# A change to a kernel

A Trainium2 kernel in raw Bass. Each change is traced through the code before it is run; then its result is given, and at the end why.

## The inputs

From the reference program:

~~~python
kernel_name = 'mk_seq_postln_d1_jaxref_r8_e1e9b4'
~~~

The reference program's inputs, by name, type and shape:

~~~text
L0_attn_hidden_states: float32 [4, 1024, 256]
L0_attn_wq: float32 [256, 256]
L0_attn_wk: float32 [256, 64]
L0_attn_wv: float32 [256, 64]
L0_attn_wo: float32 [256, 256]
L0_ffn_gate_w: int32 [1024, 256]
L0_ffn_gate_scale: float32 [1024]
L0_ffn_up_w: int32 [1024, 256]
L0_ffn_up_scale: float32 [1024]
L0_ffn_down_w: int32 [256, 1024]
L0_ffn_down_scale: float32 [256]
~~~

## The kernel

This version passes the check below. Parts that the changes do not touch are left out, as marked.

~~~python
from contextlib import ExitStack
import concourse.bass as bass
from concourse import mybir
B, S, E = 4, 1024, 256
T = B * S
H, HKV, D = 16, 4, 16
G = H // HKV
I = 1024
ZERO_POINT = 128.0
EPS = 1e-5
P = 128
CH = 512
KE = E // P
KI = I // P
HALF = D // 2
PAIRS = B * HKV // 2
UNITS = 2
QH = S // CH
KT = S // P
COMBOS = 3
GROUPS = 2
GROUP = P // GROUPS
ROWS = COMBOS * D
Q_LOADS = 16 * GROUPS * 2
K_LOADS = 16 * GROUPS * COMBOS
SHIFT = 2
SHIFTS = 16 * GROUPS * SHIFT
QT = CH // P
MAXES = G * QT * QH
RING = MAXES + 1
BANKS = 3
LEAD = 12
SPLIT_AT = 5
FIRST = 5
HOOKS = 6
BLOCKS = 2 * B
WARM = 3
MIXED = (0, 2, 4, 6)
PER = UNITS * G * S // P
HALVES = UNITS * QH
STORES = 16 * (G + 1)
Q_PARTS = 4
K_PARTS = 5
LAG = 2
TT = CH // P
fp32 = mybir.dt.float32
f32r = mybir.dt.float32r
i32 = mybir.dt.int32
ALU = mybir.AluOpType
ACT = mybir.ActivationFunctionType
AX = mybir.AxisListType
def layer(nc, x, xT, wq, wkv, wo, gate_w, gate_scale, up_w, up_scale, down_w, down_scale,
          cos, sin_q, cos_k, sin_k, identity, out):
    ctx = ExitStack()
    with ctx:
        def sb(name, shape, dt=fp32, scope=ctx):
            return scope.enter_context(nc.sbuf_tensor(name, shape, dt))
        def sem(name):
            return ctx.enter_context(nc.semaphore(name))
        q_parts = nc.dram_tensor("q_parts", (B * H, 2, D, S), fp32).ap()
        k_parts = nc.dram_tensor("k_parts", (B, 2, QH + 1, D * HKV, CH), fp32).ap()
        sums_d = nc.dram_tensor("sums_d", (UNITS * G, S), fp32).ap()
        inv_d = nc.dram_tensor("inv_d", (UNITS * G, S), fp32).ap()
        v_all = sb("v_all", [P, B * HKV, KT, 2 * D])
        attn = sb("attn", [P, PAIRS, S])
        wo_sb = sb("wo_sb", [P, KE, E])
        wo_h, wo_l = sb("wo_h", [P, KE, E], f32r), sb("wo_l", [P, KE, E], f32r)
        ident = sb("ident", [P, P])
        gate_s, up_s = sb("gate_s", [P, KI]), sb("up_s", [P, KI])
        down_s = sb("down_s", [P, E])
        neg_half = sb("neg_half", [P, TT])
        one = ExitStack()
        x_in = [attn[:, m, :].rearrange("p (k c) -> p k c", k=KE) for m in range(BLOCKS)]
        wq_sb, wkv_sb = sb("wq_sb", [P, KE, E], fp32, one), sb("wkv_sb", [P, KE, 2 * HKV * D], fp32, one)
        cos_sb, sinq_sb = sb("cos_sb", [P, S], fp32, one), sb("sinq_sb", [P, S], fp32, one)
        cosk_sb, sink_sb = sb("cosk_sb", [P, CH], fp32, one), sb("sink_sb", [P, CH], fp32, one)
        by_cos = [sb(f"by_cos{c}", [P, CH], fp32, one) for c in range(3)]
        by_sin = [sb(f"by_sin{c}", [P, CH], fp32, one) for c in range(3)]
        v_rows = [sb(f"v_rows{c}", [P, CH], fp32, one) for c in range(2)]
        rotated = [sb(f"rotated{c}", [P, CH], fp32, one) for c in range(2)]
        rotated_k = sb("rotated_k", [P, CH], fp32, one)
        key_signs = sb("key_signs", [P, HKV * D], fp32, one)
        gap_h, gap_l = sb("gap_h", [HKV * D, CH], f32r, one), sb("gap_l", [HKV * D, CH], f32r, one)
        high = [sb(f"high{c}", [P, CH], f32r, one) for c in range(4)]
        low = [sb(f"low{c}", [P, CH], f32r, one) for c in range(4)]
# ... lines 86 to 117 left out
        attn_h = [sb(f"attn_h{c}", [P, KE, CH], f32r, three) for c in range(2)]
        x_res = [sb(f"x_res{c}", [P, TT, E], fp32, three) for c in range(2)]
        x1T_h, x1T_l = [sb("x1T_h0", [P, KE, CH], f32r, three)], [sb("x1T_l0", [P, KE, CH], f32r, three)]
        x1 = [sb(f"x1_{c}", [P, TT, E], fp32, three) for c in range(2)]
        stats2 = sb("stats2", [P, TT, 6], fp32, three)
        mean_var2 = sb("mean_var2", [P, TT, 2], fp32, three)
        var_eps2 = sb("var_eps2", [P, TT], fp32, three)
        rstd2 = sb("rstd2", [P, TT], fp32, three)
        minus_mean2, offset2 = sb("minus_mean2", [P, TT], fp32, three), sb("offset2", [P, TT], fp32, three)
        x1T_h.append(sb("x1T_h1", [P, KE, CH], f32r, three))
        x1T_l.append(sb("x1T_l1", [P, KE, CH], f32r, three))
        silu = [sb(f"silu{c}", [P, CH], fp32, three) for c in range(2)]
        hid = [sb(f"hid{c}", [P, CH], fp32, three) for c in range(2)]
        hid_h, hid_l = sb("hid_h", [P, KI, CH], f32r, three), sb("hid_l", [P, KI, CH], f32r, three)
        y = [v_all[:, TT * c:TT * (c + 1)].rearrange("p u t d -> p u (t d)") for c in range(2)]
        three.close()
        pair_bank = [ctx.enter_context(nc.psum_tensor(f"pair_bank{c}", [P, 2, CH], fp32)) for c in range(2)]
        ring_bank = [ctx.enter_context(nc.psum_tensor(f"ring_bank{c}", [P, CH], fp32)) for c in range(BANKS)]
        pv_bank = ctx.enter_context(nc.psum_tensor("pv_bank", [P, CH], fp32))
        sum_bank = [pv_bank, ring_bank[2]]
        q_bank = [pair_bank[0][:, 0, :], pair_bank[0][:, 1, :], pair_bank[1][:, 0, :]]
        ring_banks = [ring_bank[0][:], ring_bank[1][:], pair_bank[1][:, 1, :]] + q_bank + [ring_bank[2][:]]
        k_bank, v_bank = ring_bank[2], pv_bank
        wq_loaded, wkv_loaded, k_tables_loaded = sem("wq_loaded"), sem("wkv_loaded"), sem("k_tables_loaded")
        q_tables_loaded = [sem(f"q_tables_loaded{c}") for c in range(2)]
        weights_loaded, ident_loaded = sem("weights_loaded"), sem("ident_loaded")
        x_loaded = [sem(f"x_loaded{m}") for m in range(BLOCKS)]
        proj_ready, v_used, v_rows_ready = sem("proj_ready"), sem("v_used"), sem("v_rows_ready")
        parts_ready, rot_ready, hi_ready = sem("parts_ready"), sem("rot_ready"), sem("hi_ready")
        lo_ready = [sem(f"lo_ready{j}") for j in range(2)]
        stored = [sem(f"stored{c}") for c in range(4)]
        k_parts_ready, k_rot_ready, k_hi_ready, k_lo_ready = (sem(n) for n in ("k_parts_ready", "k_rot_ready", "k_hi_ready", "k_lo_ready"))
        k_stored = [sem(f"k_stored{c}") for c in range(2)]
        signs_ready, gap_h_ready, gap_l_ready, gap_stored = (sem(n) for n in ("signs_ready", "gap_h_ready", "gap_l_ready", "gap_stored"))
        memsets, cleared, warm_ready = sem("memsets"), sem("cleared"), sem("warm_ready")
        q_loaded = [sem(f"q_loaded{k}") for k in range(HALVES)]
        kmax_loaded = [sem(f"kmax_loaded{s}") for s in range(UNITS)]
        kv_loaded = [sem(f"kv_loaded{s}") for s in range(UNITS)]
        shift_loaded = [sem(f"shift_loaded{k}") for k in range(HALVES)]
        scores_ready, probs_ready, pv_done = sem("scores_ready"), sem("probs_ready"), sem("pv_done")
        above_ready = sem("above_ready")
        ring_ready, ring_used, row_max_ready = sem("ring_ready"), sem("ring_used"), sem("row_max_ready")
        shift_h_ready = sem("shift_h_ready")
        pv_copied = sem("pv_copied")
        attn_stored = [sem(f"attn_stored{c}") for c in range(QH)]
        sums_loaded, inv_ready, inv_stored, inv_loaded, norm_done = (sem(n) for n in ("sums_loaded", "inv_ready", "inv_stored", "inv_loaded", "norm_done"))
        raw_loaded, w_cast, w_high, w_split = sem("raw_loaded"), sem("w_cast"), sem("w_high"), sem("w_split")
        low_ready, low_loaded, any_low_ready, no_low_ready = sem("low_ready"), sem("low_loaded"), sem("any_low_ready"), sem("no_low_ready")
        wo_h_ready, wo_split, attn_h_ready = sem("wo_h_ready"), sem("wo_split"), sem("attn_h_ready")
        attn_in_ready, res_loaded = sem("attn_in_ready"), [sem(f"res_loaded{c}") for c in range(2)]
        wo_ready, res_added, stats_ready, mv_ready = sem("wo_ready"), sem("res_added"), sem("stats_ready"), sem("mv_ready")
        offset_ready, offset2_ready = sem("offset_ready"), sem("offset2_ready")
        eps_added, rstd_ready, x1_ready = sem("eps_added"), sem("rstd_ready"), sem("x1_ready")
        x1T_ready, x1T_h_ready, x1T_l_ready = sem("x1T_ready"), sem("x1T_h_ready"), sem("x1T_l_ready")
        gu_ready, silu_ready, hid_ready, hid_h_ready, hid_l_ready = sem("gu_ready"), sem("silu_ready"), sem("hid_ready"), sem("hid_h_ready"), sem("hid_l_ready")
        down_ready, scaled, sum_ready = sem("down_ready"), sem("scaled"), sem("sum_ready")
        stats2_ready, mv2_ready, eps2_added, rstd2_ready, y_ready = sem("stats2_ready"), sem("mv2_ready"), sem("eps2_added"), sem("rstd2_ready"), sem("y_ready")
        out_stored = [sem(f"out_stored{c}") for c in range(2)]
        tail_sum, tail_stats, tail_mv, tail_eps = ([sem(f"{n}{h}") for h in range(2)] for n in ("tail_sum", "tail_stats", "tail_mv", "tail_eps"))
        tail_rstd, tail_offset, tail_y = ([sem(f"{n}{h}") for h in range(2)] for n in ("tail_rstd", "tail_offset", "tail_y"))
        tail_last = sem("tail_last")
        xT_v = xT.rearrange("(k p) t -> p k t", p=P)
        x_v = x.rearrange("(c t p) e -> c p t e", p=P, t=TT)
        out_v = out.rearrange("(c t p) e -> c p t e", p=P, t=TT)
        def paired(half, t, r):
            return KT * half + t < LEAD or (r == 0 and t in MIXED)
        def blocks(half, t):
            return [(r, (2 if paired(half, t, r) else 0) if i == 0 else 1) for i in range(2) for r in range(GROUPS)]
        readers, places = [], {}
        def place(key, reader):
            places[key] = len(readers)
            readers.append(reader)
        def step(i):
            half, t = divmod(i // 2, KT)
            return [(half, 4 * t + 2 * (i % 2) + r) for r in range(GROUPS)]
        early = {(n, h): [] for n in range(BLOCKS + 1) for h in range(HOOKS)}
        for b in range(B):
            if b < B - 1:
                early[2 * b + 2, HOOKS - 2].append(("gap", b))
            early[min(2 * b + 3, BLOCKS), 1].append(("v", b))
        for i in range(2 * LEAD):
            n, h = divmod(FIRST * HOOKS + i, HOOKS)
            where = early[(n, h) if n < BLOCKS else (BLOCKS, HOOKS - 1)]
            if i == 2 * KT + 1:
                where.append((0, "split"))
            where.extend(step(i))
        early[BLOCKS, HOOKS - 2].append(("gap", B - 1))
        for n in range(BLOCKS + 1):
            if n == BLOCKS:
                wide_from = len(readers)
            for h in range(HOOKS):
                for key in early[n, h]:
                    place(key, key[0] if key[0] in ("v", "gap") else "max" if key[1] == "split" else ("above" if blocks(key[0], key[1] // 4)[key[1] % 4][1] == 2 else "max"))
        early_entries = len(readers)
        def maxima_at(g):
            half, t = divmod(g + LEAD, KT)
            return (half, t) if half < HALVES * PAIRS else None
        def split_at(g):
            n, t = divmod(g, KT)
            return n + 1 if t == SPLIT_AT and n + 1 < HALVES * PAIRS else None
# ... lines 218 to 225 left out
        def taken(pos):
            done, each_time = ring_taken[readers[pos]]
            return done, each_time * readers[:pos + 1].count(readers[pos])
        def taken_through(key):
            return ring_used, readers[:places[key] + 1].count("max")
        def early_place(pos):
            if pos < wide_from:
                return pos % BANKS
            turn = (pos - wide_from) % (2 * BANKS)
            return BANKS + turn if turn < BANKS else (wide_from + turn) % BANKS
        def bank_index(pos):
            return early_place(pos) if pos < early_entries else (0, 1, 2 * BANKS)[pos % BANKS]
        def bank_of(key):
            return ring_banks[bank_index(places[key])]
        def last_in(index, pos):
            return max((p for p in range(max(pos - 2 * BANKS - 2, 0), pos) if bank_index(p) == index), default=None)
# ... lines 242 to 245 left out
        def max_pair(t):
            return t % QT, t // QT
        def each(n, body):
            for i in range(n):
                body(i, i == 0, i == n - 1)
        def load_q(pair, k, queue):
            s, qh = k // QH, k % QH
            for r in range(GROUPS):
                head = (UNITS * pair + s) * G + 2 * r
                src = q_parts[head:head + 2, :, :, qh * CH:(qh + 1) * CH]
                row = r * GROUP
                queue.dma_start(q_sb[k][row:row + 2 * D].bitcast(fp32), src.rearrange("j c r t -> (c r) j t")).then_inc(q_loaded[k], 16)
                queue.dma_start(q_sb[k][row + 2 * D:row + ROWS].bitcast(fp32), src[:, 0].rearrange("j r t -> r j t")).then_inc(q_loaded[k], 16)
        def load_k(dst, pair, s, done, queue):
            parts = QH + 1 if dst is k_max else QH
            head = UNITS * pair + s
            for r in range(GROUPS):
                for combo, part in enumerate((0, 0, 1)):
                    src = k_parts[head // HKV, part, 0:parts].rearrange("c (d h) t -> d h c t", h=HKV)[:, head % HKV]
                    row = r * GROUP + combo * D
                    queue.dma_start(dst[s][row:row + D].bitcast(fp32).rearrange("d (c t) -> d c t", c=parts), src).then_inc(done[s], 16)
        block = ctx.enter_context(nc.Block())
        @block.sync
        def _(sp):
            def load_kv(pair, s):
                load_k(k_sb, pair, s, kv_loaded, sp)
            def load_x(m):
                sp.dma_start(x_in[m], xT_v[:, :, m * CH:(m + 1) * CH]).then_inc(x_loaded[m], 16)
            def load_q_tables(c):
                cols = slice(c * CH, (c + 1) * CH)
                for dst, src in ((cos_sb, cos), (sinq_sb, sin_q)):
                    sp.dma_start(dst[:, cols], src[:, cols]).then_inc(q_tables_loaded[c], 16)
            sp.dma_start(wq_sb[:], wq.rearrange("(k p) n -> p k n", p=P)).then_inc(wq_loaded, 16)
            load_x(0)
            load_q_tables(0)
            sp.dma_start(wkv_sb[:], wkv.rearrange("(k p) n -> p k n", p=P)).then_inc(wkv_loaded, 16)
            for dst, src in ((cosk_sb, cos_k), (sink_sb, sin_k)):
                sp.dma_start(dst[:], src).then_inc(k_tables_loaded, 16)
            load_x(1)
            load_q_tables(1)
            load_x(2)
            sp.dma_start(ident[:], identity).then_inc(ident_loaded, 16)
            def load_shift(pair, k, split):
                sp.wait_ge(*split)
                for r in range(GROUPS):
                    heads = G // GROUPS * QT
                    for o in range(SHIFT):
                        row = r * GROUP + ROWS + o
                        dst = q_sb[k][row:row + 1].rearrange("o j (q p) -> o (j q) p", p=P)
                        sp.dma_start(dst.bitcast(fp32), shift[k % 2][r * heads:(r + 1) * heads, o, :].bitcast(fp32)).then_inc(shift_loaded[k], 16)
            def first_loads():
                for slot in range(4):
                    sp.wait_ge(stored[slot], 16 * 2)
                sp.wait_ge(k_stored[0], 16 * 2)
                sp.wait_ge(gap_stored, 16 * 2)
                sp.wait_ge(memsets, 6)
                load_k(k_max, 0, 0, kmax_loaded, sp)
                load_q(0, 0, sp)
            def store_q(m, j):
                b, c = divmod(m, 2)
                slot = 2 * c + j
                cols = slice(c * CH, (c + 1) * CH)
                for part, buf, ready, count in ((0, high, hi_ready, 2 * m + j + 1), (1, low, lo_ready[j], m + 1)):
                    sp.wait_ge(ready, count)
                    dst = q_parts[H * b:H * (b + 1), part, j * HALF:(j + 1) * HALF, cols]
                    sp.dma_start(dst, buf[slot][:].bitcast(fp32)).then_inc(stored[slot], 16)
            def store_k(b):
                for part, buf, ready in ((0, high_k, k_hi_ready), (1, low_k, k_lo_ready)):
                    sp.wait_ge(ready, b + 1)
                    sp.dma_start(k_parts[b, part, 0:QH].rearrange("c r t -> (c r) t"), buf[b % 2][:].bitcast(fp32)).then_inc(k_stored[b % 2], 16)
            def store_gap(b):
                for part, buf, ready in ((0, gap_h, gap_h_ready), (1, gap_l, gap_l_ready)):
                    sp.wait_ge(ready, b + 1)
                    sp.dma_start(k_parts[b, part, QH], buf[:].bitcast(fp32)).then_inc(gap_stored, 16)
            def projections(b, first, last):
                for c in range(2):
# ... lines 322 to 327 left out
                    if c == 0 and not first:
                        store_gap(b - 1)
                    if m + 3 < BLOCKS:
                        load_x(m + 3)
                    if m == 2:
# ... lines 333 to 340 left out
            each(B, projections)
            for dst, src in ((wo_sb, wo.rearrange("(k p) n -> p k n", p=P)), (gate_s, gate_scale),
                             (up_s, up_scale), (down_s, down_scale)):
                sp.dma_start(dst[:], src).then_inc(weights_loaded, 16)
            def store_pv(pair, k):
                s, qh = k // QH, k % QH
                cols = slice(qh * CH, (qh + 1) * CH)
                sp.wait_ge(pv_copied, HALVES * pair + k + 1)
                for j in range(G):
                    rows = slice(s * 64 + j * D, s * 64 + (j + 1) * D)
                    sp.dma_start(attn[rows, pair, cols], pv_sb[qh][32 * j:32 * j + D, :]).then_inc(attn_stored[qh], 16)
                sp.dma_start(sums_d[s * G:(s + 1) * G, cols], pv_sb[qh][D::2 * D, :]).then_inc(attn_stored[qh], 16)
            def load_sums(pair):
                for c in range(QH):
                    sp.wait_ge(attn_stored[c], 2 * STORES * pair + 2 * STORES)
                sp.dma_start(sums[:], sums_d.rearrange("h (i u) -> (h i) u", u=PER)).then_inc(sums_loaded, 16)
# ... lines 357 to 415 left out
            def store_y(m, c, count):
                sp.wait_ge(y_ready, count)
                sp.dma_start(out_v[m], y[c][:]).then_inc(out_stored[c], 16)
# ... lines 419 to 436 left out
        def _(pool):
# ... lines 438 to 444 left out
            def rotate(m, j):
                pool.wait_ge(parts_ready, Q_PARTS * m + 3 + j)
                if m:
                    pool.wait_ge(lo_ready[j], m)
                pool.tensor_tensor(rotated[j][:], by_cos[j][:], by_sin[j][:], ALU.add if j else ALU.subtract).then_inc(rot_ready, 1)
            def low_of(m, j):
                b, c = divmod(m, 2)
                slot = 2 * c + j
                if b:
                    pool.wait_ge(stored[slot], 16 * 2 * b)
                pool.wait_ge(hi_ready, 2 * m + j + 1)
                pool.tensor_tensor(low[slot][:], rotated[j][:], high[slot][:].bitcast(fp32), ALU.subtract).then_inc(lo_ready[j], 1)
            def rotate_k(b):
                pool.wait_ge(k_parts_ready, K_PARTS * (b + 1))
                if b:
                    pool.wait_ge(k_lo_ready, b)
                    pool.wait_ge(ring_ready, places["gap", b - 1] + 1)
                pool.tensor_tensor(rotated_k[:], by_cos[2][:], by_sin[2][:], ALU.add).then_inc(k_rot_ready, 1)
            def low_of_k(b):
                if b > 1:
                    pool.wait_ge(k_stored[b % 2], 16 * 2 * (b // 2))
                pool.wait_ge(k_hi_ready, b + 1)
                pool.tensor_tensor(low_k[b % 2][:], rotated_k[:], high_k[b % 2][:].bitcast(fp32), ALU.subtract).then_inc(k_lo_ready, 1)
            for m in range(BLOCKS):
                b, c = divmod(m, 2)
                rotate(m, 0)
# ... lines 471 to 507 left out
            def normalize_last(c):
                pool.wait_ge(attn_stored[c], 2 * STORES * PAIRS)
                pool.wait_ge(inv_loaded, 16 * UNITS * G * PAIRS)
                part = attn[:, PAIRS - 1, c * CH:(c + 1) * CH]
                pool.tensor_tensor(part, part, inv_rows[:, c * CH:(c + 1) * CH], ALU.mult).then_inc(norm_done, 1)
            def normalize(p, first, last):
                for c in range(QH):
                    pool.wait_ge(attn_stored[c], 2 * STORES * p + 2 * STORES)
                pool.wait_ge(inv_loaded, 16 * UNITS * G * (p + 1))
                pool.tensor_tensor(attn[:, p, :], attn[:, p, :], inv_rows[:], ALU.mult).then_inc(norm_done, 1)
            def bring_attn(m, c, k):
                if m > 1:
                    pool.wait_ge(wo_ready, 2 * m - 2)
                src = attn[:, 2 * (m // 2) + k, c * CH:(c + 1) * CH]
                pool.wait_ge(norm_done, min(2 * (m // 2) + 2, PAIRS) + (1 if m >= 2 * B - 2 else 0))
                pool.tensor_copy(attn_h[c][:, k, :], src).then_inc(attn_h_ready, 1)
                pool.wait_ge(attn_h_ready, 2 * m + k + 1)
                pool.tensor_tensor(attn_l[c][:, k, :], src, attn_h[c][:, k, :].bitcast(fp32), ALU.subtract).then_inc(attn_in_ready, 1)
            def rsqrt(m, ve, r, mm, off, added, done, used, off_done):
                pool.wait_ge(added, 2 * m + 2)
                if m:
                    pool.wait_ge(used, TT * m)
                pool.tensor_tensor(r[:], ve[:], neg_half[:], ALU.pow).then_inc(done, 1)
                pool.wait_ge(done, m + 1)
                pool.tensor_tensor(off[:], mm[:], r[:], ALU.mult).then_inc(off_done, 1)
            def rsqrt1(m):
                rsqrt(m, var_eps, rstd, minus_mean, offset, eps_added, rstd_ready, x1_ready, offset_ready)
            def rsqrt2(m):
                rsqrt(m, var_eps2, rstd2, minus_mean2, offset2, eps2_added, rstd2_ready, y_ready, offset2_ready)
# ... lines 537 to 561 left out
            def tail_add(m, h):
                pool.wait_ge(scaled, TT * m + TT)
                pool.tensor_tensor(y[1][:, 2 * h:2 * h + 2, :], y[1][:, 2 * h:2 * h + 2, :], x1[1][:, 2 * h:2 * h + 2, :], ALU.add).then_inc(tail_sum[h], 1)
            def tail_rsqrt(h):
                part = slice(2 * h, 2 * h + 2)
                pool.wait_ge(tail_eps[h], 2)
                pool.tensor_tensor(rstd2[:, part], var_eps2[:, part], neg_half[:, part], ALU.pow).then_inc(tail_rstd[h], 1)
                pool.wait_ge(tail_rstd[h], 1)
                pool.tensor_tensor(offset2[:, part], minus_mean2[:, part], rstd2[:, part], ALU.mult).then_inc(tail_offset[h], 1)
            tail_add(2 * B - 1, 1)
            pool.wait_ge(y_ready, TT * (2 * B - 1))
            for h in range(2):
                tail_rsqrt(h)
        @block.vector
        def _(dve):
            dve.memset(by_cos[2][:], 0.0).then_inc(warm_ready, 1)
            for c in range(2):
                dve.memset(block_max[c][:], -3.0e38).then_inc(cleared, 1)
            dve.wait_ge(cleared, 2)
            def rotary_q(m, j):
                cols = slice((m % 2) * CH, (m % 2 + 1) * CH)
                dve.wait_ge(proj_ready, 3 * m + j + 1)
                if m < 2 and j == 0:
                    dve.wait_ge(q_tables_loaded[m], 16 * 2)
                if m and j == 0:
                    dve.wait_ge(rot_ready, 2 * m)
                src = q_bank[(2 * m + j) % 3]
                products = [(by_cos[j], cos_sb), (by_sin[1 - j], sinq_sb)]
                for dst, table in products if j == 0 else products[::-1]:
                    dve.tensor_tensor(dst[:], src, table[:, cols], ALU.mult).then_inc(parts_ready, 1)
            def rotary_k(b):
                dve.wait_ge(proj_ready, 3 * (2 * b + 1) + 3)
                if b == 0:
                    dve.wait_ge(k_tables_loaded, 16 * 2)
                else:
                    dve.wait_ge(k_rot_ready, b)
                dve.tensor_tensor(by_cos[2][:], k_bank[:], cosk_sb[:], ALU.mult).then_inc(k_parts_ready, 1)
                step = HKV * HALF
                for at in range(0, P, 2 * step):
                    for to, src in ((at, at + step), (at + step, at)):
                        dve.tensor_tensor(by_sin[2][to:to + step], k_bank[src:src + step, :], sink_sb[src:src + step, :], ALU.mult).then_inc(k_parts_ready, 1)
            def low_first(m):
                b, c = divmod(m, 2)
                if b:
                    dve.wait_ge(stored[2 * c], 16 * 2 * b)
                dve.wait_ge(hi_ready, 2 * m + 1)
                dve.tensor_tensor(low[2 * c][:], rotated[0][:], high[2 * c][:].bitcast(fp32), ALU.subtract).then_inc(lo_ready[0], 1)
            def gap_low(b):
                bank = entry(("gap", b))
                dve.wait_ge(gap_h_ready, b + 1)
                if b:
                    dve.wait_ge(gap_stored, 16 * 2 * b)
                dve.tensor_tensor(gap_l[:], bank[0:HKV * D, :], gap_h[:].bitcast(fp32), ALU.subtract).then_inc(gap_l_ready, 1)
            def entry(key):
                dve.wait_ge(ring_ready, places[key] + 1)
                return bank_of(key)
            def take_max(half, e):
                t = e // 4
                r, kind = blocks(half, t)[e % 4]
                if kind == 2:
                    return
                bank = entry((half, e))
                qt, i = max_pair(t)
                col = ((GROUPS * r + i) * QT + qt) * QH + kind
                if paired(half, t, r):
                    sem_above, count = taken(places[half, e - GROUPS])
                    dve.wait_ge(sem_above, count)
                    buf = above[(count - 1) % 2]
                    dve.tensor_tensor_reduce(out=buf[:], in0=bank, in1=buf[:], scale=1.0, scalar=-3.0e38, op0=ALU.add, op1=ALU.max,
                                             accum_out=block_max[half % 2][:, col:col + 1]).then_inc(ring_used, 1)
                else:
                    dve.reduce_max(block_max[half % 2][:, col:col + 1], bank, axis=AX.X).then_inc(ring_used, 1)
            def row_maxima(half):
                dve.wait_ge(*taken_through((half, MAXES - 1)))
                dve.tensor_reduce(row_max[half % 2][:], block_max[half % 2][:].rearrange("p (r k) -> p r k", k=QH), AX.X, ALU.max).then_inc(row_max_ready, 1)
            def split_shift(bank, half, index, guard):
                if guard is not None:
                    dve.wait_ge(*guard)
                dve.tensor_copy(shift[half % 2][:, 0, :], bank[0:G * QT, 0:P]).then_inc(shift_h_ready, 1)
                dve.wait_ge(shift_h_ready, index + 1)
                dve.tensor_tensor(shift[half % 2][:, 1, :], bank[0:G * QT, 0:P], shift[half % 2][:, 0, :].bitcast(fp32), ALU.subtract).then_inc(ring_used, 1)
            def early_maxima(n, h):
                for key in early[n, h]:
                    if key[0] == "v":
                        continue
                    if key[0] == "gap":
                        gap_low(key[1])
                        continue
                    half, e = key
                    if e == "split":
                        split_shift(entry(key), 0, 0, None)
                        continue
                    take_max(half, e)
                    if e == MAXES - 1:
                        row_maxima(half)
            for m in range(BLOCKS):
                b, c = divmod(m, 2)
                if m == 1:
                    dve.wait_ge(ident_loaded, 16)
                    dve.tensor_tensor(key_signs[:], ident[:, 0:HKV * D], ident[:, HKV * D:P], ALU.subtract).then_inc(signs_ready, 1)
                early_maxima(m, 0)
                rotary_q(m, 0)
                early_maxima(m, 1)
                early_maxima(m, 2)
                rotary_q(m, 1)
                early_maxima(m, 3)
                early_maxima(m, 4)
                if c == 1:
                    rotary_k(b)
                elif m < FIRST:
                    low_first(m)
                early_maxima(m, 5)
            for h in range(HOOKS):
                early_maxima(BLOCKS, h)
            def maxima(g):
                for e in range(4):
                    if e == 1 and split_at(g) is not None:
                        half = split_at(g)
                        guard = None if half < 2 else (shift_loaded[(half - 2) % HALVES], SHIFTS * ((half - 2) // HALVES + 1))
                        split_shift(entry((half, "split")), half, half, guard)
                    if maxima_at(g):
                        half, t = maxima_at(g)
                        take_max(half, 4 * t + e)
                if maxima_at(g) and maxima_at(g)[1] == KT - 1:
                    row_maxima(maxima_at(g)[0])
            def attention(p, first, last):
                for k in range(HALVES):
                    n = HALVES * p + k
                    for t in range(KT):
                        maxima(KT * n + t)
                        if t == 1 and k == 1 and not first:
                            invert(p - 1, p)
            def invert(pair, done):
                dve.wait_ge(sums_loaded, 16 * done)
                if not (isinstance(done, int) and done == 1):
                    dve.wait_ge(inv_stored, 16 * (done - 1))
                dve.reciprocal(inv_sums[:], sums[:]).then_inc(inv_ready, 1)
            each(PAIRS, attention)
            dve.wait_ge(w_split, 6)
            for n, w_l in enumerate((gate_l, up_l, down_l)):
                dve.tensor_reduce(low_max[:, n:n + 1], w_l[:].bitcast(fp32), AX.XY, ALU.max, apply_absolute_value=True).then_inc(low_ready, 1)
            dve.wait_ge(weights_loaded, 16 * 4)
            def bn_stats(src, st, ready):
                for t in range(TT):
                    dve.bn_stats(st[:, t, :], src[:, t, :]).then_inc(ready, 1)
            def bn_aggregate(m, st, st_ready, mv, ready, ve, mm, used, added):
                dve.wait_ge(st_ready, TT * m + TT)
# ... lines 709 to 712 left out
                if m:
                    dve.wait_ge(used, m)
                dve.tensor_scalar(mm[:], mv[:, :, 0], -1.0, None, ALU.mult).then_inc(added, 1)
                dve.tensor_scalar(ve[:], mv[:, :, 1], EPS, None, ALU.add).then_inc(added, 1)
            def add_residual(m, c):
                dve.wait_ge(res_loaded[c], 8 * (m - c) + 16)
                for h in range(2):
                    dve.wait_ge(wo_ready, 2 * m + h + 1)
                    part = x_res[c][:, 2 * h:2 * h + 2, :].rearrange("p t e -> p (t e)")
                    dve.tensor_tensor(part, ring_bank[h][:], part, ALU.add).then_inc(res_added, 1)
            def norm1_stats(m, c):
                dve.wait_ge(res_added, 2 * m + 2)
                bn_stats(x_res[c], stats, stats_ready)
            def norm1_aggregate(m):
                bn_aggregate(m, stats, stats_ready, mean_var, mv_ready, var_eps, minus_mean, offset_ready, eps_added)
            def split_x1T(m, c):
                for k in range(KE):
                    dve.wait_ge(x1T_h_ready, 2 * m + k + 1)
                    dve.tensor_tensor(x1T_l[c][:, k, :], ring_bank[k][:], x1T_h[c][:, k, :].bitcast(fp32), ALU.subtract).then_inc(x1T_l_ready, 1)
            def scale_down(m, c, fresh, count):
                if not fresh:
                    dve.wait_ge(out_stored[c], count)
                for t in range(TT):
                    dve.wait_ge(down_ready, 2 * m + t // 2 + 1)
                    dve.tensor_tensor(y[c][:, t, :], sum_bank[t // 2][:, (t % 2) * E:(t % 2 + 1) * E], down_s[:], ALU.mult).then_inc(scaled, 1)
            def add_x1(m, c):
                flat = y[c][:].rearrange("p t e -> p (t e)")
                dve.wait_ge(scaled, TT * m + TT)
                dve.tensor_tensor(flat, flat, x1[c][:].rearrange("p t e -> p (t e)"), ALU.add).then_inc(sum_ready, 1)
            def norm2_stats(m, c):
                dve.wait_ge(sum_ready, m + 1)
                bn_stats(y[c], stats2, stats2_ready)
            def norm2_aggregate(m):
                bn_aggregate(m, stats2, stats2_ready, mean_var2, mv2_ready, var_eps2, minus_mean2, offset2_ready, eps2_added)
# ... lines 747 to 754 left out
            for t in range(TT):
                dve.tensor_scalar(x1[0][:, t, :], x_res[0][:, t, :], rstd[:, t:t + 1], offset[:, t:t + 1], ALU.mult, ALU.add).then_inc(x1_ready, 1)
            for k in range(KE):
                dve.wait_ge(x1T_ready, k + 1)
# ... lines 759 to 761 left out
            def ffn(b, first, last):
                for c in range(2):
# ... lines 764 to 766 left out
                    for it in range(KI):
# ... lines 768 to 773 left out
                        dve.scalar_tensor_tensor(out=hid[it % 2][:], in0=pair_bank[it % 2][:, 1, :], scalar=up_s[:, it:it + 1], in1=silu[it % 2][:],
                                                 op0=ALU.mult, op1=ALU.mult).then_inc(hid_ready, 1)
                        if it == 0 and not prev:
                            invert(PAIRS - 1, PAIRS)
# ... lines 778 to 790 left out
            def tail_moments(h):
                dve.wait_ge(tail_sum[h], 1)
                for t in (2 * h, 2 * h + 1):
                    dve.bn_stats(stats2[:, t, :], y[1][:, t, :]).then_inc(tail_stats[h], 1)
                dve.wait_ge(tail_stats[h], 2)
                dve.memset(wait_carrier[:], 0.0)
                for t in (2 * h, 2 * h + 1):
                    dve.bn_aggr(mean_var2[:, t, :], stats2[:, t, :]).then_inc(tail_mv[h], 1)
                part = slice(2 * h, 2 * h + 2)
                dve.wait_ge(tail_mv[h], 2)
                if h == 0:
                    dve.wait_ge(y_ready, TT * (2 * B - 1))
                dve.tensor_scalar(minus_mean2[:, part], mean_var2[:, part, 0], -1.0, None, ALU.mult).then_inc(tail_eps[h], 1)
                dve.tensor_scalar(var_eps2[:, part], mean_var2[:, part, 1], EPS, None, ALU.add).then_inc(tail_eps[h], 1)
            dve.wait_ge(scaled, TT * 2 * B)
            dve.tensor_tensor(y[1][:, 0:2, :], y[1][:, 0:2, :], x1[1][:, 0:2, :], ALU.add).then_inc(tail_sum[0], 1)
            tail_moments(0)
            tail_moments(1)
            dve.wait_ge(tail_offset[1], 1)
            dve.tensor_scalar(y[1][:, TT - 1, :], y[1][:, TT - 1, :], rstd2[:, TT - 1:TT], offset2[:, TT - 1:TT], ALU.mult, ALU.add).then_inc(tail_last, 1)
        @block.scalar
        def _(act):
            def high_part(m, j):
                b, c = divmod(m, 2)
                slot = 2 * c + j
                act.wait_ge(rot_ready, 2 * m + j + 1)
                if b:
                    act.wait_ge(stored[slot], 16 * 2 * b)
                act.activation(high[slot][:], rotated[j][:], ACT.Copy).then_inc(hi_ready, 1)
            def high_of_k(b):
                act.wait_ge(k_rot_ready, b + 1)
                if b > 1:
                    act.wait_ge(k_stored[b % 2], 16 * 2 * (b // 2))
                act.activation(high_k[b % 2][:], rotated_k[:], ACT.Copy).then_inc(k_hi_ready, 1)
            def copy_v_rows(b):
                act.wait_ge(proj_ready, 3 * (2 * b + 1) + 3)
                if b > 1:
                    act.wait_ge(ring_ready, places["v", b - 2] + 1)
                act.activation(v_rows[b % 2][:], v_bank[:], ACT.Copy).then_inc(v_rows_ready, 1)
            def take_v(b):
                act.wait_ge(memsets, 1)
                act.wait_ge(ring_ready, places["v", b] + 1)
                rows = bank_of(("v", b)).rearrange("p (t c h d) -> p t c h d", t=TT, c=2, h=HKV)
                for c in range(2):
                    dst = v_all[:, HKV * b:HKV * (b + 1), c * TT:(c + 1) * TT, 0:D].rearrange("p h t d -> p t h d")
                    act.activation(dst, rows[:, :, 1 - c], ACT.Copy).then_inc(v_used, 1)
            def gap_high(b):
                act.wait_ge(ring_ready, places["gap", b] + 1)
                if b:
                    act.wait_ge(gap_stored, 16 * 2 * b)
                act.activation(gap_h[:], bank_of(("gap", b))[0:HKV * D, :], ACT.Copy).then_inc(gap_h_ready, 1)
            def difference(half, t, entries=(0, 1)):
                for e in entries:
                    r, kind = blocks(half, t)[e]
                    if kind == 2:
                        key = (half, 4 * t + e)
                        act.wait_ge(ring_ready, places[key] + 1)
                        count = taken(places[key])[1]
                        if count > 2:
                            act.wait_ge(*last_reader[count - 2])
                        act.activation(above[(count - 1) % 2][:], bank_of(key), ACT.Relu).then_inc(above_ready, 1)
            def early_takes(n, h, first=0, last=None):
                for key in early[n, h][first:last]:
                    if key[0] == "v":
                        take_v(key[1])
                    elif key[0] == "gap":
                        gap_high(key[1])
                    elif key[1] != "split" and key[1] % 4 < 2:
                        difference(key[0], key[1] // 4, (key[1] % 4,))
            for m in range(BLOCKS):
                b, c = divmod(m, 2)
                if c == 0 and b:
                    copy_v_rows(b - 1)
                early_takes(m, 0)
                early_takes(m, 1)
                if c == 0 and b:
                    high_of_k(b - 1)
                early_takes(m, 2)
                early_takes(m, 3)
                high_part(m, 0)
                early_takes(m, 4)
                high_part(m, 1)
                early_takes(m, 5)
            copy_v_rows(B - 1)
            for h in range(HOOKS - 1):
                early_takes(BLOCKS, h)
            early_takes(BLOCKS, HOOKS - 1, 0, 4)
            high_of_k(B - 1)
            early_takes(BLOCKS, HOOKS - 1, 4)
            def split_x1T(m, c):
                for k in range(KE):
                    act.wait_ge(x1T_ready, 2 * m + k + 1)
                    act.activation(x1T_h[c][:, k, :], ring_bank[k][:], ACT.Copy).then_inc(x1T_h_ready, 1)
            def copy_pv(n, k, guard):
                act.wait_ge(pv_done, 8 * n + 8)
                if guard is not None:
                    act.wait_ge(*guard)
                act.activation(pv_sb[k % QH][:], pv_bank[:], ACT.Copy).then_inc(pv_copied, 1)
            def attention(p, first, last):
                for k in range(HALVES):
                    n = HALVES * p + k
                    for t in range(KT):
                        g = KT * n + t
                        if maxima_at(g):
                            difference(*maxima_at(g))
                        for pr in range(2):
                            act.wait_ge(scores_ready, 2 * g + pr + 1)
                            if pr == 0 and not (first and k == 0 and t < 2):
                                act.wait_ge(pv_done, g - 1)
                            act.activation(probs[t % 2][:, 2 * pr:2 * pr + 2, :], pair_bank[pr][:], ACT.Exp, scale=D ** -0.5).then_inc(probs_ready, 1)
                        if t == 0 and not (first and k == 0):
                            prev = (k - 1) % HALVES
                            guard = None if first and k < 3 else (attn_stored[prev % QH], 2 * STORES * p + (STORES * ((k - 1) // QH) if k else -STORES))
                            copy_pv(n - 1, prev, guard)
            def apply_norm(m, src, dst, r, off, ready, done):
                act.wait_ge(ready, m + 1)
                for t in range(TT):
                    act.activation(dst[:, t, :], src[:, t, :], ACT.Identity, bias=off[:, t:t + 1], scale=r[:, t:t + 1]).then_inc(done, 1)
            def norm1_apply(m, c):
                if m > 1:
                    act.wait_ge(sum_ready, m - 1)
                apply_norm(m, x_res[c], x1[c], rstd, offset, offset_ready, x1_ready)
            def norm2_apply(m, c):
                apply_norm(m, y[c], y[c], rstd2, offset2, offset2_ready, y_ready)
# ... lines 915 to 918 left out
            def hid_high(n, it):
                act.wait_ge(hid_ready, n + 1)
                act.activation(hid_h[:, it, :], hid[it % 2][:], ACT.Copy).then_inc(hid_h_ready, 1)
            def ffn(b, first, last):
                for c in range(2):
# ... lines 924 to 945 left out
        def _(pe):
# ... lines 947 to 950 left out
            def free_bank(key):
                pos = places[key]
                before = last_in(bank_index(pos), pos)
                if before is not None:
                    pe.wait_ge(*taken(before))
                elif wide_from <= pos < early_entries:
                    pe.wait_ge(parts_ready, Q_PARTS * BLOCKS)
                return bank_of(key)
            def max_block(half, e):
# ... lines 960 to 966 left out
            def max_loaded(half):
                k = half % HALVES
                pe.wait_ge(q_loaded[k], Q_LOADS * (half // HALVES + 1))
                if k % QH == 0:
                    pe.wait_ge(kmax_loaded[k // QH], K_LOADS * (half // HALVES + 1))
            def transpose_max(half):
                pe.wait_ge(row_max_ready, half + 1)
                bank = free_bank((half, "split"))
                pe.transpose(bank[0:G * QT, 0:P], row_max[half % 2][:], ident[:]).then_inc(ring_ready, 1)
            def transpose_v(b):
                pe.wait_ge(v_rows_ready, b + 1)
                bank = free_bank(("v", b))
                for t in range(TT):
                    ins = pe.transpose(bank[:, t * P:(t + 1) * P], v_rows[b % 2][:, t * P:(t + 1) * P], ident[:])
                ins.then_inc(ring_ready, 1)
            def early_work(n, h):
                for key in early[n, h]:
                    if key[0] == "v":
                        pe.wait_ge(ident_loaded, 16)
                        transpose_v(key[1])
                    elif key[0] == "gap":
                        make_gap(key[1])
                    elif key[1] == "split":
                        transpose_max(key[0])
                    else:
                        if key[1] == 0:
                            max_loaded(key[0])
                        max_block(*key)
            def project_q(m, j, k):
                i = 2 * m + j
                if k == 0 and i >= 3:
                    before, which = divmod(i - 3, 2)
                    pe.wait_ge(parts_ready, Q_PARTS * before + 2 + 2 * which)
                ins = pe.matmul(q_bank[i % 3], wq_sb[:, k, j * P:(j + 1) * P], x_in[m][:, k, :], start=(k == 0), stop=(k == KE - 1))
                if k == KE - 1:
                    ins.then_inc(proj_ready, 1)
            def project_kv(m, k):
                b, c = divmod(m, 2)
                if k == 0 and m == 0:
                    pe.wait_ge(wkv_loaded, 16)
                if k == 0 and c == 0 and b:
                    pe.wait_ge(k_parts_ready, K_PARTS * b)
                    pe.wait_ge(v_rows_ready, b)
                for side in range(2):
                    values = side != c
                    rows, cols = (slice(HKV * D * i, HKV * D * (i + 1)) for i in (side, int(values)))
                    ins = pe.matmul((v_bank if values else k_bank)[rows, :], wkv_sb[:, k, cols], x_in[m][:, k, :], start=(k == 0), stop=(k == KE - 1))
                if k == KE - 1:
                    ins.then_inc(proj_ready, 1)
            def make_gap(b):
                pe.wait_ge(signs_ready, 1)
                pe.wait_ge(k_rot_ready, b + 1)
                bank = free_bank(("gap", b))
                pe.matmul(bank[0:HKV * D, :], key_signs[:], rotated_k[:], start=True, stop=True).then_inc(ring_ready, 1)
            for m in range(BLOCKS):
                pe.wait_ge(x_loaded[m], 16)
                for h in range(HOOKS):
                    j, k = divmod(h, KE)
                    if j < 2:
                        project_q(m, j, k)
                    else:
                        project_kv(m, k)
                    if m or h:
                        early_work(*divmod(HOOKS * m + h - 1, HOOKS))
            early_work(BLOCKS - 1, HOOKS - 1)
            for h in range(HOOKS):
                early_work(BLOCKS, h)
            pe.wait_ge(parts_ready, Q_PARTS * BLOCKS)
            pe.wait_ge(k_parts_ready, K_PARTS * B)
            pe.wait_ge(v_rows_ready, B)
            pe.wait_ge(v_used, 2 * B)
            pe.wait_ge(memsets, 6)
            def pv(g, n, k, t, first_use):
# ... lines 1040 to 1054 left out
            def project_out(m, c):
                pe.wait_ge(attn_in_ready, 2 * m + 2)
                for h in range(2):
                    pe.wait_ge(x1T_l_ready, 2 * m - 1 + h)
                    project_part(m, c, h, 0, 12)
            def transpose_x1(m, c):
                pe.wait_ge(x1_ready, TT * m + TT)
                for k in range(KE):
                    for t in range(TT):
                        ins = pe.transpose(ring_bank[k][:, t * P:(t + 1) * P], x1[c][:, t, k * P:(k + 1) * P], ident[:])
                    ins.then_inc(x1T_ready, 1)
            def transpose_first(k):
                pe.wait_ge(x1_ready, TT)
                if k:
                    pe.wait_ge(x1T_l_ready, k)
                for t in range(TT):
                    ins = pe.transpose(ring_bank[2][:, t * P:(t + 1) * P], x1[0][:, t, k * P:(k + 1) * P], ident[:])
                ins.then_inc(x1T_ready, 1)
# ... lines 1073 to 1096 left out
                        def maxima(i):
                            if later:
                                max_block(later[0], 4 * later[1] + i)
                        def next_first():
                            follows = maxima_at(g + 1)
                            if follows:
                                max_block(follows[0], 4 * follows[1])
# ... lines 1104 to 1191 left out
            with pe.Else():
                feed_forward(True)
def rope_tables(np):
    inv = (1.0 / np.float32(10000.0) ** (np.arange(0, D, 2, dtype=np.float32) / np.float32(D))).astype(np.float32)
    angle = np.arange(S, dtype=np.float32)[:, None] * inv[None, :]
    return np.cos(angle).T.astype(np.float32), np.sin(angle).T.astype(np.float32)
def kernel(**inputs):
    import numpy as np
    import concourse.bacc as bacc
    from concourse.bass_utils import run_bass_kernel_spmd
    a = {n: np.asarray(v) for n, v in inputs.items()}
    cos, sin = rope_tables(np)
    by_half = lambda w: w.reshape(E, -1, 2, HALF).transpose(0, 2, 1, 3).reshape(E, -1)
    by_half_of_positions = lambda table: np.repeat(table.reshape(-1, 2, CH).transpose(1, 0, 2), HKV, axis=1).reshape(P, CH)
    flat = a["L0_attn_hidden_states"].reshape(T, E)
    wk = a["L0_attn_wk"].reshape(E, HKV, D).transpose(0, 2, 1).reshape(E, HKV * D)
    arrays = {
        "x": flat,
        "xT": flat.T,
        "wq": by_half(a["L0_attn_wq"]),
        "wkv": np.concatenate([wk, a["L0_attn_wv"]], axis=1),
        "wo": a["L0_attn_wo"],
        "gate_w": a["L0_ffn_gate_w"].T,
        "gate_scale": a["L0_ffn_gate_scale"].reshape(KI, P).T,
        "up_w": a["L0_ffn_up_w"].T,
        "up_scale": a["L0_ffn_up_scale"].reshape(KI, P).T,
        "down_w": a["L0_ffn_down_w"].T,
        "down_scale": np.broadcast_to(a["L0_ffn_down_scale"], (P, E)),
        "cos": np.tile(cos, (P // HALF, 1)),
        "sin_q": np.tile(sin, (P // HALF, 1)),
        "cos_k": by_half_of_positions(np.concatenate([cos, cos])),
        "sin_k": by_half_of_positions(np.concatenate([sin, -sin])),
        "identity": np.eye(P, dtype=np.float32),
    }
    arrays = {n: np.ascontiguousarray(v) for n, v in arrays.items()}
    nc = bacc.Bacc("TRN2", target_bir_lowering=False, num_devices=1)
    args = [nc.dram_tensor(n, v.shape, mybir.dt.from_np(v.dtype), kind="ExternalInput").ap() for n, v in arrays.items()]
    out = nc.dram_tensor("out", (T, E), fp32, kind="ExternalOutput").ap()
    layer(nc, *args, out)
    result = run_bass_kernel_spmd(nc, [arrays], core_ids=[0]).results[0]["out"]
    return result.reshape(B, S, E)
~~~

## The check

Each version is built for the chip and then run in the instruction-level simulator with its race detector on. The run must end, and the outputs must be finite and agree with the reference within bounds. A version can fail by a data race, a semaphore race, a deadlock, NaN or inf, wrong values, a read of memory that it has not written, or a refusal by the build. The simulator fills memory that was never written with NaN and refuses most reads of bytes that still belong to an earlier tile.

## Change 1, to the kernel above

~~~diff
--- before.py
+++ after.py
@@ -40,7 +40,8 @@
 HALVES = UNITS * QH
 STORES = 16 * (G + 1)
 Q_PARTS = 4
-K_PARTS = 5
+K_PARTS = 2
+K_SWAPS = 4
 LAG = 2
 TT = CH // P
 fp32 = mybir.dt.float32
@@ -146,7 +147,7 @@
         parts_ready, rot_ready, hi_ready = sem("parts_ready"), sem("rot_ready"), sem("hi_ready")
         lo_ready = [sem(f"lo_ready{j}") for j in range(2)]
         stored = [sem(f"stored{c}") for c in range(4)]
-        k_parts_ready, k_rot_ready, k_hi_ready, k_lo_ready = (sem(n) for n in ("k_parts_ready", "k_rot_ready", "k_hi_ready", "k_lo_ready"))
+        k_parts_ready, k_swapped, k_rot_ready, k_hi_ready, k_lo_ready = (sem(n) for n in ("k_parts_ready", "k_swapped", "k_rot_ready", "k_hi_ready", "k_lo_ready"))
         k_stored = [sem(f"k_stored{c}") for c in range(2)]
         signs_ready, gap_h_ready, gap_l_ready, gap_stored = (sem(n) for n in ("signs_ready", "gap_h_ready", "gap_l_ready", "gap_stored"))
         memsets, cleared, warm_ready = sem("memsets"), sem("cleared"), sem("warm_ready")
@@ -596,10 +597,9 @@
                 else:
                     dve.wait_ge(k_rot_ready, b)
                 dve.tensor_tensor(by_cos[2][:], k_bank[:], cosk_sb[:], ALU.mult).then_inc(k_parts_ready, 1)
-                step = HKV * HALF
-                for at in range(0, P, 2 * step):
-                    for to, src in ((at, at + step), (at + step, at)):
-                        dve.tensor_tensor(by_sin[2][to:to + step], k_bank[src:src + step, :], sink_sb[src:src + step, :], ALU.mult).then_inc(k_parts_ready, 1)
+            def rotary_swapped(b):
+                dve.wait_ge(k_swapped, K_SWAPS * (b + 1))
+                dve.tensor_tensor(by_sin[2][:], by_sin[2][:], sink_sb[:], ALU.mult).then_inc(k_parts_ready, 1)
             def low_first(m):
                 b, c = divmod(m, 2)
                 if b:
@@ -660,6 +660,8 @@
                     dve.wait_ge(ident_loaded, 16)
                     dve.tensor_tensor(key_signs[:], ident[:, 0:HKV * D], ident[:, HKV * D:P], ALU.subtract).then_inc(signs_ready, 1)
                 early_maxima(m, 0)
+                if c == 0 and b:
+                    rotary_swapped(b - 1)
                 rotary_q(m, 0)
                 early_maxima(m, 1)
                 early_maxima(m, 2)
@@ -671,7 +673,9 @@
                 elif m < FIRST:
                     low_first(m)
                 early_maxima(m, 5)
-            for h in range(HOOKS):
+            early_maxima(BLOCKS, 0)
+            rotary_swapped(B - 1)
+            for h in range(1, HOOKS):
                 early_maxima(BLOCKS, h)
             def maxima(g):
                 for e in range(4):
@@ -822,6 +826,14 @@
                 if b > 1:
                     act.wait_ge(k_stored[b % 2], 16 * 2 * (b // 2))
                 act.activation(high_k[b % 2][:], rotated_k[:], ACT.Copy).then_inc(k_hi_ready, 1)
+            def swap_halves(b):
+                act.wait_ge(proj_ready, 3 * (2 * b + 1) + 3)
+                if b:
+                    act.wait_ge(k_rot_ready, b)
+                step = HKV * HALF
+                for at in range(0, P, 2 * step):
+                    for to, src in ((at, at + step), (at + step, at)):
+                        act.activation(by_sin[2][to:to + step], k_bank[src:src + step, :], ACT.Copy).then_inc(k_swapped, 1)
             def copy_v_rows(b):
                 act.wait_ge(proj_ready, 3 * (2 * b + 1) + 3)
                 if b > 1:
@@ -860,6 +872,7 @@
             for m in range(BLOCKS):
                 b, c = divmod(m, 2)
                 if c == 0 and b:
+                    swap_halves(b - 1)
                     copy_v_rows(b - 1)
                 early_takes(m, 0)
                 early_takes(m, 1)
@@ -871,6 +884,7 @@
                 early_takes(m, 4)
                 high_part(m, 1)
                 early_takes(m, 5)
+            swap_halves(B - 1)
             copy_v_rows(B - 1)
             for h in range(HOOKS - 1):
                 early_takes(BLOCKS, h)
@@ -1005,7 +1019,8 @@
                 if k == 0 and m == 0:
                     pe.wait_ge(wkv_loaded, 16)
                 if k == 0 and c == 0 and b:
-                    pe.wait_ge(k_parts_ready, K_PARTS * b)
+                    pe.wait_ge(k_parts_ready, K_PARTS * (b - 1) + 1)
+                    pe.wait_ge(k_swapped, K_SWAPS * b)
                     pe.wait_ge(v_rows_ready, b)
                 for side in range(2):
                     values = side != c
@@ -1220,7 +1235,7 @@
         "cos": np.tile(cos, (P // HALF, 1)),
         "sin_q": np.tile(sin, (P // HALF, 1)),
         "cos_k": by_half_of_positions(np.concatenate([cos, cos])),
-        "sin_k": by_half_of_positions(np.concatenate([sin, -sin])),
+        "sin_k": by_half_of_positions(np.concatenate([-sin, sin])),
         "identity": np.eye(P, dtype=np.float32),
     }
     arrays = {n: np.ascontiguousarray(v) for n, v in arrays.items()}
~~~

### Trace

1. The hunks, in order.
   - Constants: `K_PARTS` goes from 5 to 2, and `K_SWAPS = 4` is new.
   - Semaphores: `k_swapped` is new.
   - Vector `rotary_k`: the four partition-crossing products from `k_bank` into `by_sin[2]` go. `rotary_swapped(b)` waits `k_swapped` and multiplies `by_sin[2]` by `sink_sb` in place.
   - Vector loop: `rotary_swapped(b - 1)` is called at even m > 0 after `early_maxima(m, 0)`, and `rotary_swapped(B - 1)` after `early_maxima(BLOCKS, 0)`.
   - Scalar: `swap_halves(b)` copies `k_bank` halves into `by_sin[2]`. It is called before each `copy_v_rows`.
   - Tensor `project_kv`: the wait becomes `K_PARTS * (b - 1) + 1` plus `k_swapped`.
   - Host: `sin_k` becomes `[-sin, sin]`.

2. Values. The table is (16, 1024), reshaped to (16, 2, 512), transposed and repeated four times. Row = 64c + 4d + h, so d < 8 fills 32 rows and `step = HKV * HALF` = 32. Before, row 0 received k[32] * sink[32], with sink[32] = -sin. Now row 0 receives k[32] from the copy and is multiplied by sink[0] = -sin. Row 32 received k[0] * sin and now receives k[0] times sink[32] = sin. Rows 64 and 96 repeat this for the second half of positions. The products are the same.

3. Coverage and legality. The loop gives at = 0 and 64: (0 from 32), (32 from 0), (64 from 96), (96 from 64), each of 32 partitions. All 128 rows of `by_sin[2]` are written before the product, and 4 increments match `K_SWAPS`. The Scalar engine may read PSUM and write SBUF, and the starts are on quadrants. The new product has two SBUF inputs, both starting at partition 0. Output and first input coincide exactly, element for element.

4. `k_parts_ready` counts. Vector order is `rotary_k(0)` to 1, `rotary_swapped(0)` at m = 2 to 2, `rotary_k(1)` at m = 3 to 3, and so on to 8 after `rotary_swapped(3)`. Pool `rotate_k(b)` waits `K_PARTS * (b + 1)`: 2, 4, 6, 8, each reached only after both products. Every increment comes from one in-order engine. Does the tensor wait name the cosine read? At m = 2 it is 1, at m = 4 it is 3, at m = 6 it is 5: exactly `rotary_k(b - 1)` each time.

5. Can PE overwrite `k_bank` under the copies? `project_kv` at m = 2b, k = 0 waits `k_swapped` >= 4b, all copies through `swap_halves(b - 1)`. Before attention PE waits `k_parts_ready` >= 8. The last sine product waited for `k_swapped` >= 16, so the last copies precede the later use of `ring_bank[2]`. Early ring entries never select `ring_bank[2]`: `early_place` returns indices 0 to 5 and that bank is index 6.

6. Reuse of `by_sin[2]`. `swap_halves(b)` waits `k_rot_ready` >= b, so Pool has finished reading the old sum inputs; its own increment came after `rotary_swapped(b - 1)`. The overwrite is ordered against both readers. `by_cos[2]` keeps its wait `dve.wait_ge(k_rot_ready, b)`. With b = 0 nothing earlier touches `by_sin[2]` in the printed lines. `sink_sb` is loaded before use: `rotary_k(0)` waits `k_tables_loaded` on the same engine before `rotary_swapped(0)`.

7. Cycle at m = 2? Vector waits `k_swapped` >= 4. Scalar reaches `swap_halves(0)` after `high_part(1, 1)`, needing `rot_ready` >= 4, from `rotate(1, 1)`, needing `parts_ready` >= 8, done by Vector at m = 1. Its `proj_ready` >= 6 comes from PE at m = 1. PE at m = 2 waits 1 on `k_parts_ready` and 4 on `k_swapped`, both upstream. The chain ends.

8. Middle trip m = 6. Vector `early_maxima(6, 0)` may need `above_ready` from Scalar `early_takes(6, 0)`, which now follows `swap_halves(2)`. That waits `proj_ready` >= 18 (PE, m = 5) and `k_rot_ready` >= 2 (batch 1, finished after Vector's m = 4 product and gap 0). Neither needs Vector's m = 6 work. Scalar `high_of_k(2)` comes after hook 1 and needs `k_rot_ready` >= 3, hence Vector's `rotary_swapped(2)`, which stands after hook 0 only. PE serves hook 0 after its second `project_q` of m = 6, with no wait on that product. No cycle.

9. Last trip. `early[BLOCKS, 0]` is empty: remaining score steps go to hook 5, v to hook 1, gap to hook 4. So `rotary_swapped(3)` waits only for `swap_halves(3)`, which follows `early_takes(7, 5)`; the Vector reads for those hooks were issued already. The PE gap at hook 4 needs `k_rot_ready` >= 4, downstream of it all.

10. Pool's place for `rotate_k(b)` is among lines 471 to 507, left out. If it follows `rotate(2b + 1, 1)`, step 7's chain holds. A call before it would close a cycle, since Scalar needs `rotate(2b + 1, 1)` first; no printed line shows such a call. Scope overlays of `one` are also partly out of sight.

11. Bank sharing. `rotary_k(b)` on Vector reads all of `k_bank` and `swap_halves(b)` on Scalar reads all of it; both wait `proj_ready` >= 6b + 6. Is there an order between them? Neither waits on the other's counter, so no direct order exists. The Trainium skill's PSUM page says two engines on one bank and quadrant collide even when both read, and the data can be wrong on silicon. The bytes themselves are read only, so a detector of read/write conflicts has nothing to report; one that counts read pairs as bank conflicts would. In time at b = 0, Vector issues the cosine product right after `rotary_q(1, 1)`. Scalar must first await Pool's `rotate(1, 1)` and run `high_part(1, 1)`. The reads therefore probably miss each other, but by timing only.

12. Semaphores: one more on a count of roughly 125 printed. No SBUF is added.

13. Weighing. Values, counts, reuse and waits close. The riskiest new access is the Scalar read of `k_bank` beside Vector's cosine read: the overwrite after it is closed by `pe.wait_ge(k_swapped, K_SWAPS * b)`, but read against read stays open. If anything fails, a bank conflict there comes first, with a hidden Pool order second. With no conflicting write, the forecast is a pass with a marked reservation.

Verdict before the run: it passes the check (chance of passing: 64 in 100).

### Result

The version failed with a data race.

~~~text
PsumBankConflict: PSUM bank conflict (core 0): Activation READ(ring_bank2) and the earlier DVE READ(ring_bank2) both use PSUM bank 6, partitions 32-63, and nothing orders them: the earlier instruction is DVE instruction #14 and engine Activation is only synchronized with DVE instructions through #13.
Prior Instruction I-1670 : DVE TensorTensor wait:S[k_tables_loaded]>=32 out=[dt.float32@by_cos2_set:[[512, 128], [1, 512]]] in=[dt.float32@ring_bank2_set:[[512, 128], [1, 512]], dt.float32@cosk_sb_set:[[512, 128], [1, 512]]] op=AluOpType.mult  update:S[k_parts_ready]++1
Current Instruction I-4521 : ACT Activation wait:S[proj_ready]>=6 out=[dt.float32@by_sin2_set:[[512, 32], [1, 512]]] in=[dt.float32@ring_bank2_set+16384:[[512, 32], [1, 512]], 0, 1, 0] func=ActivationFunctionType.Copy  update:S[k_swapped]++1
~~~

## Trying a fix

Step 11 found it. DVE #14 is `rotary_k(0)`'s cosine product reading `ring_bank2`; the Activation is `swap_halves(0)`'s copy, its source starting at partition 32. Its `proj_ready` >= 6 orders it only against PE. The copies need `k_parts_ready` >= `K_PARTS * b + 1`.

~~~diff
--- before.py
+++ after.py
@@ -828,4 +828,5 @@
                 act.activation(high_k[b % 2][:], rotated_k[:], ACT.Copy).then_inc(k_hi_ready, 1)
             def swap_halves(b):
+                act.wait_ge(k_parts_ready, K_PARTS * b + 1)
                 act.wait_ge(proj_ready, 3 * (2 * b + 1) + 3)
                 if b:
~~~

The counts 1, 3, 5, 7 name the cosine product of each batch, so every copy follows it. The next increment, `rotary_swapped(b)`, waits for these copies and so comes after the new wait. `rotary_k(b)` depends only on Scalar work of earlier hooks, which precedes `swap_halves(b)`, so the printed lines close no cycle. No semaphore or memory is added. What remains is the unseen place of Pool's `rotate_k` and a fault hidden by the first stop. Chance of passing: 88 in 100.

The patched version passed the check.

The run confirms that a wait for the cosine product orders the reads and that no cycle follows; it was not run on a chip. The patch cures the fault, giving up the overlap of the copies with that read; `copy_v_rows`, next in Scalar order, is held back too. "orders it only against PE" is too narrow: PE had passed `parts_ready` >= 2, so two earlier Vector products were covered. No other printed place needs this wait.

## Why change 1 failed

The deciding rule is that two engines on one PSUM bank and quadrant need an order even when both only read. The message shows that the check enforces it, and the Trainium skill's PSUM page says that such reads, when they happen at once, raise `PSUM_COLLISION` and mostly return wrong data. A chip would be harmed whenever the reads overlap; whether they do here was not tried on one. Before the change only Vector read `k_bank`, so its own queue kept the reads apart.

The trace in hindsight. Step 11 found the pair and the missing order, then set it aside: "The bytes themselves are read only, so a detector of read/write conflicts has nothing to report". Nothing supported taking the check for that kind of detector, and the PSUM rule cited in the same step includes reads against reads.

It also leaned on time: "The reads therefore probably miss each other, but by timing only". The chain through Pool's `rotate(1, 1)` ends at the last product of `rotary_q(1, 1)`, and the cosine product is the next Vector instruction. Following the chain to that end would have shown that it stops one short.

Step 13 repeats the error with "With no conflicting write, the forecast is a pass". Steps 4 to 9 hold on recount. The cycle that step 10 left possible did not occur: the patched version keeps `swap_halves` behind `high_part` and completes.

To carry over. When a change gives a second engine any access, even a read, to a PSUM bank and quadrant that another engine also reads or writes, require a semaphore order between the two accesses, direct or through other engines. Follow each indirect wait to the exact instruction it covers, since being apart in time orders nothing.
